# A change to a kernel

A Trainium2 kernel in raw Bass. Each change is traced through the code before it is run; then its result is given, and at the end why.

## The inputs

From the reference program:

~~~python
kernel_name = 'mk_prb_d1_jaxref_r4_6976b7'
~~~

The reference program's inputs, by name, type and shape:

~~~text
L0_attn_x: float32 [4, 2048, 256]
L0_attn_Wq: float32 [256, 1024]
L0_attn_Wk: float32 [256, 1024]
L0_attn_Wv: float32 [256, 512]
L0_attn_conv_q: float32 [1024, 4]
L0_attn_conv_k: float32 [1024, 4]
L0_attn_conv_v: float32 [512, 4]
L0_attn_Wb: float32 [256, 8]
L0_attn_Wa: float32 [256, 8]
L0_attn_A_log: float32 [8]
L0_attn_dt_bias: float32 [8]
L0_attn_Wg: float32 [256, 512]
L0_attn_norm_w: float32 [64]
L0_attn_Wo: float32 [512, 256]
L0_ffn_Wg: float32 [256, 8]
L0_ffn_W1: float32 [8, 256, 512]
L0_ffn_b1: float32 [8, 512]
L0_ffn_W2: float32 [8, 512, 256]
L0_ffn_b2: float32 [8, 256]
~~~

## The kernel

This version passes the check below. Parts that the changes do not touch are left out, as marked.

~~~python
from contextlib import ExitStack
import concourse.bass as bass
from concourse import mybir
ALU = mybir.AluOpType
ACT = mybir.ActivationFunctionType
F32 = mybir.dt.float32
BF16 = mybir.dt.bfloat16
I32 = mybir.dt.int32
AX_X = mybir.AxisListType.X
P = 128
GROUP = 4
GT = GROUP * P
# ... lines 13 to 17 left out
H = 8
DK = 128
DV = 64
TAPS = 4
QKV = 2 * H + H * DV // P
# ... lines 23 to 28 left out
LANES = 4
CT = P // LANES
LT = GROUP * CT
NSTAT = 4 + LANES
def bc(ap, axis, n):
    ap = ap.unsqueeze(axis)
    shape = list(ap.shape)
    shape[axis] = n
    return ap.to_broadcast(shape)
def col(t, i):
    return t[:, bass.ds(i, 1)]
def build(nc, x, Wq, Wk, Wv, cq, ck, cv, Wb, Wa, A_log, dt_bias, Wg, norm_w, Wo, Wr, W1, b1, W2, b2, out):
# ... lines 41 to 53 left out
    with ExitStack() as ctx:
        def sb(name, shape, dt=F32):
            return ctx.enter_context(nc.sbuf_tensor(name, shape, dt))
        keep = {
            "ident": sb("ident", [P, P]), "tri_q": sb("tri_q", [P, CT]), "tri_gt": sb("tri_gt", [P, P]),
            "ones": sb("ones", [P, P]),
            "slot": sb("slot", [P, NT, 2], I32),
            "wtop": sb("wtop", [P, NT, 2]),
            "tile_expert": sb("tile_expert", [1, MT], I32),
# ... lines 63 to 69 stand in the diff
            [(attention_params["wqkv"][:, :, a * P:b * P], w.rearrange("(c p) n -> p c n", p=P)) for a, b, w in
             ((0, H, Wq), (H, 2 * H, Wk), (2 * H, QKV, Wv))]
            + [(attention_params["cw"][:, a:b, :], w.rearrange("(c p) k -> p c k", p=P)) for a, b, w in
# ... lines 73 to 79 stand in the diff
                        expert_ctx.enter_context(nc.semaphore("moe_loaded_" + name)))
            expert_params = (
# ... lines 82 to 89 left out
def norm_and_route(nc, keep, dims, xf, Wr, Wb, Wa, A_log, dt_bias, xn_d, xnT_d, xg_d, stat_d, expert_params):
# ... lines 91 to 94 left out
    with ExitStack() as ctx:
        def sb(name, shape, dt=F32):
            return ctx.enter_context(nc.sbuf_tensor("route_" + name, shape, dt))
        def sem(name):
            return ctx.enter_context(nc.semaphore("route_" + name))
# ... lines 100 to 111 left out
        psT = ctx.enter_context(nc.psum_tensor("route_psT", [P, 2, DC, GT], F32))
        psL = ctx.enter_context(nc.psum_tensor("route_psL", [P, 2, 512], F32))
        psR = ctx.enter_context(nc.psum_tensor("route_psR", [P, 2, 512], F32))
# ... lines 115 to 120 left out
        consts, params, xn_made = sem("consts"), sem("params"), sem("xn_made")
# ... lines 122 to 127 left out
        step, a_step, mm_step, p_step = sem("route_step"), sem("route_exp"), sem("route_mm"), sem("route_iota")
# ... lines 129 to 131 left out
        NCONST = 12 + 2 * (LANES - 1) + LANES
# ... lines 133 to 183 left out
        def _(dve):
# ... lines 185 to 198 left out
            def scale(i, par):
# ... lines 200 to 234 left out
            def link(ins):
                n[0] += 1
                ins.then_inc(step, 1)
                dve.wait_ge(step, n[0])
# ... lines 239 to 312 left out
        def _(act):
# ... lines 314 to 333 left out
            for k in range(2 + LANES):
                act.wait_ge(mm_step, 2 + k)
                src = (psR[:, 0], psR[:, 1], psL[:, 0], psL[:, 1], psT[:, 0, 0], psT[:, 0, 1])[k]
# ... lines 337 to 383 left out
def experts(nc, keep, dims, expert_params, xn_d, xg_d, yg_d, attention_sources, attention_loaded):
    B, T, N, NT, NG, MT = dims
    ident, slot, tile_expert = keep["ident"], keep["slot"], keep["tile_expert"]
    with ExitStack() as ctx:
        def sb(name, shape, dt=F32):
            return ctx.enter_context(nc.sbuf_tensor("moe_" + name, shape, dt))
        def pair(name):
            return [ctx.enter_context(nc.psum_tensor(f"moe_{name}{i}", [P, 512], F32)) for i in range(2)]
        def sem(name):
            return ctx.enter_context(nc.semaphore("moe_" + name))
# ... lines 394 to 472 left out
        def _(act):
# ... lines 474 to 478 left out
            def step(cur, nxt, prev):
# ... lines 480 to 496 left out
        def _(dve):
# ... lines 498 to 501 left out
            def step(cur, nxt, prev):
# ... lines 503 to 518 left out
        def _(pe):
# ... lines 520 to 527 left out
            def step(cur, nxt, prev):
# ... lines 529 to 559 left out
def attention(nc, keep, dims, loaded_params, NPARAM, xf, xnT_d, yg_d, stat_d, of):
    B, T, N, NT, NG, MT = dims
    ident, tri_q, tri_gt = keep["ident"], keep["tri_q"], keep["tri_gt"]
    U = GROUP * H
    HU = U // 2
# ... lines 565 to 571 stand in the diff
    with ExitStack() as ctx:
        def sb(name, shape, dt=F32):
            return ctx.enter_context(nc.sbuf_tensor("att_" + name, shape, dt))
        wqkv, wg, wo, cw, nw, params = (loaded_params[n] for n in ("wqkv", "wg", "wo", "cw", "nw", "loaded"))
        identb = sb("identb", [P, P], BF16); negb = sb("negb", [P, HU, CT], BF16)
# ... lines 577 to 579 left out
        kT = sb("kT", [P, 2, H, GT]); qT = sb("qT", [P, H, GT]); vc = sb("vc", [P, VC, GT]); sq = sb("sq", [P, 2, 2, GT])
# ... lines 581 to 601 stand in the diff
        pS = ctx.enter_context(nc.psum_tensor("att_psS", [P, 2, 512], F32))
        pD, pE = pS[:, 0], pS[:, 1]
        norm_bank = pB[:, 1, :]
# ... lines 605 to 614 stand in the diff
        consts = ctx.enter_context(nc.semaphore("att_consts"))
        xt_loaded, xr_loaded, y_loaded, mst_loaded = (ctx.enter_context(nc.semaphore("att_" + n)) for n in ("xt_loaded", "xr_loaded", "y_loaded", "mst_loaded"))
        out_stored = [ctx.enter_context(nc.semaphore(f"att_out_stored{i}")) for i in range(2)]
# ... lines 618 to 624 stand in the diff
        def wait(eng, name, count):
            if not isinstance(count, int) or count + CREDIT > 0:
                eng.wait_ge(s[name], count + CREDIT)
        def apart(eng):
# ... lines 629 to 637 stand in the diff
                return qT[:, 2 * k:2 * k + 2, :]
            if k < H:
                return kT[:, par, 2 * k - H:2 * k - H + 2, :]
            return vc[:, 2 * (k - H):2 * (k - H) + 2, :]
        def pair_bank(j):
            return pA if j < KP or j % 2 else pC
        def by_lane(ap):
            return ap.rearrange("p (l t) -> p l t", l=LANES)
        def pair_by_lane(ap):
            return ap.rearrange("p h (l t) -> p h l t", l=LANES)
        def lane_rows(l):
            return slice(CT * l, CT * l + CT)
        def lane_cols(l, c):
            return slice(LT * l + CT * c, LT * l + CT * c + CT)
        def heads(ap):
            return ap.rearrange("p (h v) -> p h v", h=H)
# ... lines 654 to 657 left out
        def units(cp):
            return slice(HU * cp, HU * cp + HU)
# ... lines 660 to 704 left out
        def _(pe):
# ... lines 706 to 712 stand in the diff
                    last = MM(dst[lane_rows(l), :], columns[:, lane_cols(l, c)], ident[:, :], start=True, stop=True, tile_position=(0, CT * l))
                return last
            def project(m, j):
                if j == 0:
                    pe.wait_ge(xt_loaded, 16 * m + 16)
                    wait(pe, "qk_used", 2 * m)
                elif j < KP:
                    wait(pe, "taps_done", PAIRS * m + j)
                elif j == KP:
# ... lines 722 to 727 stand in the diff
                for h in range(2):
                    for c in range(DC):
                        last = MM(pair_bank(j)[:, h, :], wqkv[:, c, (2 * k + h) * P:(2 * k + h + 1) * P], xt[:, c, :], start=(c == 0), stop=(c == DC - 1))
                last.then_inc(s["proj_ready"], 1)
            def project_gate(m, c):
                if c == 0:
                    wait(pe, "oT_done", GROUP * m)
                elif c == 1:
                    wait(pe, "fin_done", GROUP * m)
                else:
                    wait(pe, "gate_done", GROUP * m + c - 1)
                for d in range(DC):
                    for l in range(LANES):
                        last = MM(token_bank(c)[lane_rows(l), :], xt[:, d, lane_cols(l, c)], wg[:, d, :], start=(d == 0), stop=(d == DC - 1),
                                  tile_position=(0, CT * l))
                last.then_inc(s["gate_ready"], 1)
            def norms(m, jj):
# ... lines 745 to 752 stand in the diff
                    last = MM(norm_bank[32 * i:32 * i + 32, :], sel[:, 32:64], sq[:, i // 2, i % 2, :], start=True, stop=True,
                              tile_position=(0, 32 * i))
                last.then_inc(s["norms_mm"], 1)
            def norms_turn(m, jj):
                wait(pe, "nrows_done", GROUP * m + jj + 1)
                for c in range(GROUP):
                    last = turn_lanes(norm_bank[:, c * P:(c + 1) * P], norm_rows, c)
                last.then_inc(s["ntr_ready"], 1)
            def decays(m, cp):
                wait(pe, "qg_ready", 2 * m + cp + 1)
                if cp == 0:
                    wait(pe, "norm_read", GROUP * m)
                else:
                    wait(pe, "dec_done", 2 * m + 1)
                MM(pB[:, 1, :], tri_gt[:, :], qg[:, :, :, :], start=True, stop=False)
# ... lines 768 to 781 stand in the diff
                wait(pe, "taps_done", PAIRS * (m + 1))
                for i in range(HU):
                    for l in range(LANES):
                        cols = lane_cols(l, 2 * cp + i // H)
# ... lines 786 to 788 left out
            def values(m, c):
                n = GROUP * m + c
                wait(pe, "silu_done", PAIRS * m + KP + VP)
                if c < 2:
                    wait(pe, "gate_done", GROUP * m + 3 + c)
                else:
                    wait(pe, "vr_done", n - 1)
                for j in range(VC):
                    last = turn_lanes(token_bank(c)[:, j * P:(j + 1) * P], vc[:, j, :], c)
                last.then_inc(s["vtr_ready"], 1)
# ... lines 799 to 806 stand in the diff
            def read_keys(m, par, c):
                n = GROUP * m + c
                if c == 0:
                    wait(pe, "taps_done", PAIRS * (m + 1))
                wait(pe, "s_done", n)
# ... lines 812 to 817 left out
            def read_queries(m, c):
                n = GROUP * m + c
                wait(pe, "oT_done", n - 1)
                for h in range(H):
                    for l in range(LANES):
# ... lines 823 to 829 stand in the diff
                apart(pe)
# ... lines 831 to 865 stand in the diff
                n = GROUP * m + c
                wait(pe, "o3_done", n + 1)
                if c + 1 < GROUP:
                    wait(pe, "t2_done", n + 2)
                else:
                    wait(pe, "s_done", n + 1)
                for j in range(VC):
                    last = TR(turned(c)[:, j * P:(j + 1) * P], O3[:, j * P:(j + 1) * P], ident[:, :])
                last.then_inc(s["otr_ready"], 1)
            def out(m, c):
                n = GROUP * m + c
                wait(pe, "oT_done", n + 1)
                wait(pe, "s_done", n + (2 if c + 1 < GROUP else 1))
                wait(pe, "fin_done", n)
                for j in range(VC):
                    last = MM(pE[:, 0:D], oT[:, j, :], wo[:, j, :], start=(j == 0), stop=(j == VC - 1))
# ... lines 882 to 913 stand in the diff
                decays(0, 0)
                project(0, 1)
                decays(0, 1)
                project(0, 2)
                norms(0, 0)
                project(0, 3)
                norms_turn(0, 0)
                after_keys(0, 0, None)
            def scan(m, par, f):
# ... lines 923 to 941 stand in the diff
                        norms(f, 0)
                    if more and c == 3:
                        norms_turn(f, 0)
# ... lines 945 to 953 left out
        def _(act):
# ... lines 955 to 958 left out
            A = nc.scalar.activation
            def tap3(m, par, j):
                wait(act, "proj_ready", PAIRS * m + j + 1)
                if j == 0:
                    wait(act, "ks_ready", GROUP * (m - 1))
                    wait(act, "ktok_ready", 2 * GROUP * (m - 1))
                if j == KP:
                    wait(act, "vtr_ready", GROUP * m)
# ... lines 967 to 987 stand in the diff
                wait(act, "silu_done", PAIRS * m + j + 1)
# ... lines 989 to 991 left out
                A(sq[:, i % 2], conv_dst(j, par), ACT.Square).then_inc(s["sq_ready"], 1)
            def norm_copy(m, jj):
                wait(act, "norms_mm", GROUP * m + jj + 1)
                A(norm_rows, norm_bank, ACT.Copy).then_inc(s["nrows_done"], 1)
            def silu_gate(m, c):
                wait(act, "gate_ready", GROUP * m + c + 1)
                wait(act, "o3_done", GROUP * m)
                A(gate[:, c, :], token_bank(c), ACT.Silu).then_inc(s["gate_done"], 1)
# ... lines 1000 to 1003 left out
            def tokens(m, par, c, g):
                n = GROUP * m + c
                if g == 0:
                    wait(act, "sup_ready", 2 * (n - 1))
                    act.wait_ge(mst_loaded, 16 * m + 16)
                wait(act, "ktok_ready", 2 * n + g + 1)
                for h in range(4 * g, 4 * g + 4):
                    last = A(ktok[:, c % 2, h, :], pB[:, 0, (h % 4) * P:(h % 4 + 1) * P], ACT.Copy, scale=mst[:, par, c, 3, h:h + 1])
                last.then_inc(s["ktok_done"], 1)
            def read(m, par, c):
                n = GROUP * m + c
                wait(act, "s_read", n + 1)
                wait(act, "o_sum", n)
# ... lines 1017 to 1022 stand in the diff
                wait(act, "wo_ready", n)
                A(oT[:, :, :], turned(c).rearrange("p (j n) -> p j n", j=VC), ACT.Copy).then_inc(s["oT_done"], 1)
            def after_keys(f, par, m):
                silu(f, par, 3)
                squares(f, par, 3)
                tap3(f, par, 4)
                if m is not None:
                    turn(m, 3)
                norm_copy(f, 1)
# ... lines 1032 to 1060 stand in the diff
                silu(0, 0, 0)
                squares(0, 0, 0)
                tap3(0, 0, 1)
# ... lines 1064 to 1072 left out
            def scan(m, par, f):
                more = f is not None
                other = 1 - par
                for c in range(GROUP):
                    if more and c == 3:
                        norm_copy(f, 0)
# ... lines 1079 to 1090 stand in the diff
                    if more and c < 2:
                        decays(f, other, c)
# ... lines 1093 to 1098 left out
        def _(dve):
            credits(dve, "vector")
            dve.wait_ge(params, 16 * NPARAM)
# ... lines 1102 to 1115 stand in the diff
                        late = by_lane(dst[:, h, :])[:, :, d:LT]
                        V.scalar_tensor_tensor(out=late, in0=by_lane(src[:, h, :])[:, :, 0:LT - d], scalar=cw[:, 2 * k + h, TAPS - 1 - d:TAPS - d],
# ... lines 1118 to 1125 stand in the diff
            def all_taps(m, par, j):
                for _ in taps(m, par, j):
                    pass
            def norm_group(m, jj):
                wait(dve, "ntr_ready", GROUP * m + jj + 1)
                a, r = (1, jj) if jj < 2 else (0, jj - 2)
                if jj == 0:
                    wait(dve, "knorm_done", m)
                if jj == 2:
                    wait(dve, "qscale_done", m)
                V.tensor_scalar(nkq[:, :, a, 4 * r:4 * r + 4], norm_bank.rearrange("p (c i s) -> p c i s", c=GROUP, i=4)[:, :, :, 0], L2_EPS, None,
                                ALU.add).then_inc(s["norm_read"], 1)
# ... lines 1138 to 1142 left out
                V.tensor_tensor(eps[:, par], rn[:, :, :], mst[:, par, :, 0, :], op=ALU.mult).then_inc(s["eps_done"], 1)
# ... lines 1144 to 1147 left out
                V.tensor_tensor(at, pA[:, cp, :].rearrange("p (u n) -> p u n", u=HU), at, op=ALU.mult).then_inc(s["qk_used"], 1)
            def values(m, c):
                n = GROUP * m + c
                wait(dve, "vtr_ready", n + 1)
                wait(dve, "knorm_done", m + 1)
                wait(dve, "r_done", GROUP * m)
                V.tensor_tensor(heads(vr[:, c, :]), heads(token_bank(c)), bc(knorm[:, c, :], 2, DV), op=ALU.mult).then_inc(s["vr_done"], 1)
# ... lines 1155 to 1179 stand in the diff
                    tmp = lane_t[:, 0:(31 - j) * j].rearrange("p (i j) -> p i j", j=j)
# ... lines 1181 to 1194 stand in the diff
            def residual(m, c):
                n = GROUP * m + c
                wait(dve, "ks_scaled", n + 1)
# ... lines 1198 to 1214 stand in the diff
                wait(dve, "aw_ready", n + 1)
                wait(dve, "t2_done", n + 1)
                wait(dve, "o3_done", n)
                V.tensor_tensor(O[:, :], pC[:, 0, :], t2[:, :], op=ALU.add).then_inc(s["o_sum"], 1)
# ... lines 1219 to 1224 left out
                V.scalar_tensor_tensor(out=xr[:, c, :], in0=yb[:, c, 0, :], scalar=wt[:, c, 0:1], in1=xr[:, c, :], op0=ALU.mult, op1=ALU.add).then_inc(s["acc1_done"], 1)
# ... lines 1226 to 1228 left out
                V.scalar_tensor_tensor(out=xr[:, c, :], in0=yb[:, c, 1, :], scalar=wt[:, c, 1:2], in1=xr[:, c, :], op0=ALU.mult, op1=ALU.add).then_inc(s["acc2_done"], 1)
            def squares_sum(m, c):
# ... lines 1231 to 1233 left out
                V.tensor_reduce(ss[:, :], heads(osq), op=ALU.add, axis=AX_X).then_inc(s["ss_done"], 1)
            def scale_out(m, c):
                n = GROUP * m + c
# ... lines 1237 to 1243 stand in the diff
                n = GROUP * m + c
                wait(dve, "acc2_done", n + 1)
                wait(dve, "wo_ready", n + 1)
                V.tensor_tensor(xr[:, c, :], pE[:, 0:D], xr[:, c, :], op=ALU.add).then_inc(s["fin_done"], 1)
            def after_keys(f, par, m):
# ... lines 1249 to 1273 stand in the diff
                for j in range(KP):
                    all_taps(0, 0, j)
                after_keys(0, 0, None)
            def scan(m, par, f):
                more = f is not None
                for c in range(GROUP):
                    read(m, par, c)
                    residual(m, c)
# ... lines 1282 to 1292 stand in the diff
                    if c:
                        out(m, c - 1)
# ... lines 1295 to 1301 left out
        def _(pool):
            credits(pool, "gpsimd")
            G = pool
            G.memset(identb[:, :], 0.0).then_inc(consts, 1)
            G.memset(half[:, :, :], 0.5).then_inc(consts, 1)
            G.memset(mhalf[:, :, :], -0.5).then_inc(consts, 1)
            G.memset(tails[:, :, :, :], 0.0).then_inc(consts, 1)
# ... lines 1309 to 1315 stand in the diff
            G.wait_ge(consts, NCONST)
            G.wait_ge(params, 16 * NPARAM)
            def tap_weight(d, w):
                return bc(cw[:, :, d:d + 1], 2, LANES).to_broadcast([P, QKV, LANES, w])
# ... lines 1320 to 1322 left out
                G.tensor_tensor(corr[:, :, :, 0:3], tails[:, :, :, 0:3], tap_weight(0, 3), op=ALU.mult).then_inc(s["corr_step"], 1)
                for d in (1, 2):
                    w = 3 - d
                    G.tensor_tensor(ctmp[:, :, :, 0:w], tails[:, :, :, d:3], tap_weight(d, w), op=ALU.mult).then_inc(s["corr_step"], 1)
# ... lines 1327 to 1332 left out
            def gather(m):
                wait(G, "acc2_done", GROUP * m)
                apart(G)
                G.tensor_copy(wt[:, :, :], keep["wtop"][:, bass.ds(GROUP * m, GROUP), :]).then_inc(s["wt_done"], 1)
                G.tensor_copy(sidx[:, :, :], keep["slot"][:, bass.ds(GROUP * m, GROUP), :]).then_inc(s["sidx_done"], 1)
                wait(G, "sidx_done", m + 1)
                apart(G)
# ... lines 1340 to 1358 stand in the diff
                G.tensor_tensor(knorm[:, :, :], nkq[:, :, 1, :], half[:, :, :], op=ALU.pow).then_inc(s["knorm_done"], 1)
            def query_powers(m):
                wait(G, "norm_read", GROUP * m + 4)
                G.tensor_tensor(qscale[:, :, :], nkq[:, :, 0, :], mhalf[:, :, :], op=ALU.pow).then_inc(s["qscale_done"], 1)
            def read(m, par, c):
                n = GROUP * m + c
                wait(G, "s_done", n)
                G.wait_ge(mst_loaded, 16 * m + 16)
                G.tensor_tensor(Sd[:, :, :].rearrange("p l (h v) -> p l h v", h=H), S[:, :, :].rearrange("p l (h v) -> p l h v", h=H),
                                bc(mst[:, par, c, 4:4 + LANES, :], 3, DV), op=ALU.mult).then_inc(s["sd_done"], 1)
# ... lines 1369 to 1375 stand in the diff
                n = GROUP * m + c
                wait(G, "ss_done", n + 1)
# ... lines 1378 to 1391 left out
                apart(G)
                G.tensor_scalar(fo[:, :], f1[:, :], DK ** -0.5, None, ALU.mult).then_inc(s["f_done"], 1)
# ... lines 1394 to 1404 stand in the diff
                decay_sums(0, 0, 0)
                decay_sums(0, 0, 1)
                after_keys(0, 0)
            def scan(m, par, f):
# ... lines 1409 to 1412 left out
                for c in range(GROUP):
# ... lines 1414 to 1419 stand in the diff
                if more:
# ... lines 1421 to 1440 left out
~~~

## The check

Each version is built for the chip and then run in the instruction-level simulator with its race detector on. The run must end, and the outputs must be finite and agree with the reference within bounds. A version can fail by a data race, a semaphore race, a deadlock, NaN or inf, wrong values, a read of memory that it has not written, or a refusal by the build. The simulator fills memory that was never written with NaN and refuses most reads of bytes that still belong to an earlier tile. The race detector takes semaphore waits and drains, with what follows from them, as order. Queue order serves between TensorE's matmuls and transposes, except in the row-tile case below; on another engine it does not order a compute instruction's write after an earlier compute instruction's read, whatever the distance. It also counts as data races, when nothing orders them, two engines on one PSUM bank and 32-partition quadrant, reads included; two matmuls from different row tiles of one tiling mode into one bank and quadrant; and two Pool instructions in which different Q7 cores both read or both write the same 16 partitions, the cores being counted from each operand's start partition. A wait on an engine's compute instruction covers its earlier compute instructions. Most reads of SBUF or PSUM bytes last written under another tensor's name are refused, padding included.

## Change 1, to the kernel above

~~~diff
--- before.py
+++ after.py
@@ -63,7 +63,7 @@
         }
         attention_params = {
             "wqkv": sb("att_wqkv", [P, DC, QKV * P]), "wg": sb("att_wg", [P, DC, H * DV]), "wo": sb("att_wo", [P, VC, D]),
-            "cw": sb("att_cw", [P, QKV, TAPS]), "nw": sb("att_nw", [P, DV]),
+            "cw": sb("att_cw", [P, QKV, TAPS]), "nw": sb("att_nw", [P, 1]),
             "loaded": ctx.enter_context(nc.semaphore("att_params")),
         }
         attention_sources = (
@@ -73,7 +73,8 @@
                ((0, H, cq), (H, 2 * H, ck), (2 * H, QKV, cv))]
             + [(attention_params["wg"][:, :, :], Wg.rearrange("(c p) n -> p c n", p=P)),
                (attention_params["wo"][:, :, :], Wo.rearrange("(c p) n -> p c n", p=P)),
-               (attention_params["nw"][:, :], norm_w.rearrange("(a n) -> a n", a=1).to_broadcast([P, DV]))])
+               (attention_params["nw"][0:DV, :], norm_w.rearrange("(n a) -> n a", a=1)),
+               (attention_params["nw"][DV:P, :], norm_w.rearrange("(n a) -> n a", a=1))])
         with ExitStack() as expert_ctx:
             def load(name, shape, source):
                 return (expert_ctx.enter_context(nc.sbuf_tensor("moe_" + name, shape, F32)), source,
@@ -565,7 +566,7 @@
     PAIRS = QKV // 2
     KP = H // 2
     VP = VC // 2
-    INVERT = 4 + 2 * 30
+    INVERT = 6 + 2 * 30
     HV = H * DV
     DONE = 16 * LANES
     assert U == 32 and CT == 32 and B == LANES and T == NG * LT
@@ -581,21 +582,20 @@
         tails = sb("tails", [P, QKV, LANES, 3]); corr = sb("corr", [P, QKV, LANES, 3]); ctmp = sb("ctmp", [P, QKV, LANES, 3])
         gate = sb("gate", [P, GROUP, HV])
         mst = sb("mst", [P, 2, GROUP, NSTAT, H]); wt = sb("wt", [P, GROUP, 2]); sidx = sb("sidx", [P, GROUP, 2], I32)
-        nkq = sb("nkq", [P, GROUP, 2, H]); rn = sb("rn", [P, GROUP, H]); eps = sb("eps", [P, 2, GROUP, H])
+        nkq = sb("nkq", [P, GROUP, 2, H]); eps_lane = sb("eps_lane", [P, CT]); rn = sb("rn", [P, GROUP, H]); eps = sb("eps", [P, 2, GROUP, H])
         knorm = sb("knorm", [P, GROUP, H]); qscale = sb("qscale", [P, GROUP, H])
         qg = sb("qg", [P, 2, H, CT])
-        Y = sb("Y", [P, 2, U, CT]); AT = sb("AT", [P, 2, U, CT])
+        Y = sb("Y", [P, U, CT]); AT = sb("AT", [P, 2, U, CT])
         lanes = sb("lanes", [P, 2, CT, CT]); vr = sb("vr", [P, GROUP, HV]); ktok = sb("ktok", [P, 2, H, P])
         S = sb("S", [P, LANES, HV]); Sd = sb("Sd", [P, LANES, HV])
         passing = sb("passing", [P, 2, HV]); ks, osq = passing[:, 0], passing[:, 1]
-        R = sb("R", [P, HV]); W1s = sb("Wp", [P, HV])
+        R = sb("R", [P, HV]); W = sb("W", [P, H, LANES, DV])
         t2 = sb("t2", [P, HV]); O = sb("O", [P, HV]); O3 = sb("O3", [P, HV])
         ss = sb("ss", [P, H]); f1 = sb("f1", [P, H]); f2 = sb("f2", [P, H]); f3 = sb("f3", [P, H]); f4 = sb("f4", [P, H]); fo = sb("fo", [P, H])
         oT = sb("oT", [P, VC, P]); yb = sb("yb", [P, GROUP, 2, D]); xr = sb("xr", [P, GROUP, D])
         lane_n, lane_x = lanes[:, 0], lanes[:, 1]
         lane_t = R[:, 0:256]
         norm_rows = sq[:, 1, 1, :]
-        oldest = passing
         pA = ctx.enter_context(nc.psum_tensor("att_psA", [P, 2, 512], F32))
         pB = ctx.enter_context(nc.psum_tensor("att_psB", [P, 2, 512], F32))
         pC = ctx.enter_context(nc.psum_tensor("att_psC", [P, 2, 512], F32))
@@ -605,10 +605,10 @@
         names = {
             "tensor": "proj_ready gate_ready norms_mm ntr_ready dexp_ready kk_ready qk_ready vtr_ready ktok_ready "
                       "ks_ready s_read w_ready aw_ready sup_ready otr_ready wo_ready",
-            "scalar": "tap3_done silu_done sq_ready nrows_done old_ready gate_done dec_done ktok_done t2_done oT_done",
-            "vector": "tap taps_done tails_done norm_read rn_done eps_done kk_used y_made qk_used vr_done elim "
-                      "ks_scaled r_done w1_done o_sum s_half s_done ss_done o2_done o3_done acc1_done acc2_done fin_done",
-            "gpsimd": "wt_done sidx_done corr_step corr_done qg_ready old_added gatew_done knorm_done "
+            "scalar": "tap3_done tails_done silu_done sq_ready nrows_done gate_done dec_done ktok_done w_spread t2_done oT_done",
+            "vector": "tap taps_done norm_read rn_done eps_done kk_used y_made qk_used vr_done elim "
+                      "ks_scaled r_done o_sum s_half s_done ss_done o2_done o3_done acc1_done acc2_done fin_done",
+            "gpsimd": "wt_done sidx_done corr_step corr_done qg_ready knorm_done "
                       "qscale_done sd_done osq_done f_step f5_done f_done",
         }
         s = {n: ctx.enter_context(nc.semaphore("att_" + n)) for group in names.values() for n in group.split()}
@@ -618,7 +618,7 @@
         block = ctx.enter_context(nc.Block())
         passed = ctx.enter_context(nc.semaphore("att_passed"))
         masks = ctx.enter_context(nc.semaphore("att_masks"))
-        NCONST = 9
+        NCONST = 11
         def credits(eng, which):
             for n in names[which].split():
                 eng.sem_inc(s[n], CREDIT)
@@ -629,9 +629,7 @@
             eng.sem_inc(passed, 1)
         ORDER = list(range(H // 2, H)) + list(range(H, PAIRS)) + list(range(H // 2))
         NORMED = list(range(KP)) + list(range(KP + VP, PAIRS))
-        SHARED = list(range(7, PAIRS))
-        NS = len(SHARED)
-        tap_ops = [2 * (TAPS - 2) if j in SHARED else 2 * (TAPS - 1) for j in range(PAIRS)]
+        TAP_OPS = 2 * (TAPS - 1)
         def conv_dst(j, par):
             k = ORDER[j]
             if k < H // 2:
@@ -706,7 +704,7 @@
             credits(pe, "tensor")
             pe.wait_ge(params, 16 * NPARAM)
             pe.wait_ge(consts, NCONST)
-            pe.wait_ge(masks, 1)
+            pe.wait_ge(masks, 2)
             MM, TR = nc.tensor.matmul, nc.tensor.transpose
             def turn_lanes(dst, columns, c):
                 for l in range(LANES):
@@ -722,6 +720,8 @@
                     wait(pe, "o_sum", GROUP * m)
                     wait(pe, "t2_done", GROUP * m)
                     wait(pe, "oT_done", GROUP * m - 1)
+                elif j == KP + 1:
+                    wait(pe, "kk_used", 2 * m + 2)
                 else:
                     wait(pe, "taps_done", PAIRS * m + j - 1)
                 k = ORDER[j]
@@ -745,8 +745,6 @@
                 wait(pe, "sq_ready", 2 * GROUP * m + 2 * jj + 2)
                 if jj == 0:
                     wait(pe, "dec_done", 2 * m + 2)
-                elif jj == 2:
-                    wait(pe, "kk_used", 2 * m + 2)
                 else:
                     wait(pe, "norm_read", GROUP * m + jj)
                 for i in range(4):
@@ -768,14 +766,10 @@
                 MM(pB[:, 1, :], identb[:, :], negb[:, :, :], start=False, stop=True).then_inc(s["dexp_ready"], 1)
             def keys(m, par, cp):
                 wait(pe, "silu_done", PAIRS * m + KP)
-                if cp == 0:
-                    wait(pe, "ktok_done", 2 * GROUP * m)
-                else:
-                    wait(pe, "norm_read", GROUP * m + 2)
                 for i in range(HU):
                     for l in range(LANES):
                         kc = kT[:, par, i % H, lane_cols(l, 2 * cp + i // H)]
-                        last = MM(pB[lane_rows(l), cp, CT * i:CT * i + CT], kc, kc, start=True, stop=True, tile_position=(0, CT * l))
+                        last = MM(pA[lane_rows(l), cp, CT * i:CT * i + CT], kc, kc, start=True, stop=True, tile_position=(0, CT * l))
                 last.then_inc(s["kk_ready"], 1)
             def queries(m, par, cp):
                 wait(pe, "silu_done", PAIRS * (m + 1))
@@ -799,8 +793,6 @@
             def tokens(m, par, c, g):
                 n = GROUP * m + c
                 wait(pe, "ktok_done", 2 * n + g)
-                if c == 0 and g == 0:
-                    wait(pe, "kk_used", 2 * m + 1)
                 for h in range(4):
                     last = turn_lanes(pB[:, 0, h * P:(h + 1) * P], kT[:, par, 4 * g + h, :], c)
                 last.then_inc(s["ktok_ready"], 1)
@@ -823,7 +815,7 @@
                         last = MM(pC[lane_rows(l), 1, DV * h:DV * h + DV], qT[:, h, lane_cols(l, c)], S[:, l, DV * h:DV * h + DV],
                                   start=True, stop=True, tile_position=(0, CT * l))
                 last.then_inc(s["s_read"], 1)
-            def solve(m, par, c):
+            def solve(m, c):
                 n = GROUP * m + c
                 wait(pe, "elim", INVERT * (m + 1))
                 wait(pe, "r_done", n + 1)
@@ -831,35 +823,31 @@
                 for h in range(H):
                     for l in range(LANES):
                         r = lane_rows(l)
-                        last = MM(pC[r, 0, DV * h:DV * h + DV], Y[r, par, c * H + h, :], R[r, DV * h:DV * h + DV],
+                        last = MM(pC[r, 0, DV * h:DV * h + DV], Y[r, c * H + h, :], R[r, DV * h:DV * h + DV],
                                   start=True, stop=True, tile_position=(CT * l, CT * l))
                 last.then_inc(s["w_ready"], 1)
             def apply_state(m, c, two):
                 n = GROUP * m + c
+                wait(pe, "w_spread", 2 * n + two + 1)
                 if two == 0:
-                    wait(pe, "w1_done", n + 1)
                     wait(pe, "ktok_done", 2 * n + 2)
                     wait(pe, "fin_done", n - 1 if c else n)
                     wait(pe, "s_done", n)
                     wait(pe, "vr_done", GROUP * (m + 1))
                 else:
                     wait(pe, "s_half", n + 1)
-                apart(pe)
                 for h in range(H):
-                    for i in range(2):
-                        l = 2 * two + i
-                        r = lane_rows(l)
-                        last = MM(pS[:, i, DV * h:DV * h + DV], ktok[r, c % 2, h, :], W1s[r, DV * h:DV * h + DV],
-                                  start=True, stop=True, tile_position=(CT * l, 0))
+                    last = MM(pS[:, h // 4, 2 * DV * (h % 4):2 * DV * (h % 4) + 2 * DV], ktok[:, c % 2, h, :], W[:, h, 2 * two:2 * two + 2, :],
+                              start=True, stop=True)
                 last.then_inc(s["sup_ready"], 1)
             def apply_scores(m, par, c):
                 n = GROUP * m + c
-                wait(pe, "w1_done", n + 1)
+                wait(pe, "w_spread", 2 * n + 2)
                 apart(pe)
                 for h in range(H):
                     for l in range(LANES):
                         r = lane_rows(l)
-                        last = MM(pC[r, 0, DV * h:DV * h + DV], AT[r, par, c * H + h, :], W1s[r, DV * h:DV * h + DV],
+                        last = MM(pC[r, 0, DV * h:DV * h + DV], AT[r, par, c * H + h, :], W[r, h, l, :],
                                   start=True, stop=True, tile_position=(CT * l, CT * l))
                 last.then_inc(s["aw_ready"], 1)
             def turn(m, c):
@@ -882,32 +870,34 @@
                 last.then_inc(s["wo_ready"], 1)
             def after_keys(f, par, m):
                 project(f, 4)
+                keys(f, par, 0)
+                keys(f, par, 1)
                 if m is not None:
                     turn(m, 3)
                 norms(f, 1)
-                project(f, 5)
                 norms_turn(f, 1)
                 if m is not None:
                     out(m, 3)
-                keys(f, par, 0)
-                keys(f, par, 1)
+                project(f, 5)
                 project_gate(f, 0)
+                tokens(f, par, 0, 0)
+                project_gate(f, 1)
+                tokens(f, par, 0, 1)
                 project(f, 6)
-                project_gate(f, 1)
-                tokens(f, par, 0, 0)
+                tokens(f, par, 1, 0)
+                project_gate(f, 2)
+                tokens(f, par, 1, 1)
                 project(f, 7)
-                project_gate(f, 2)
-                tokens(f, par, 0, 1)
+                project_gate(f, 3)
                 project(f, 8)
-                project_gate(f, 3)
+                values(f, 0)
+                values(f, 1)
+                project(f, 9)
                 norms(f, 2)
-                project(f, 9)
                 norms_turn(f, 2)
-                for c in range(GROUP):
-                    values(f, c)
-                norms(f, 3)
+                values(f, 2)
+                values(f, 3)
                 queries(f, par, 0)
-                norms_turn(f, 3)
                 queries(f, par, 1)
             def first():
                 project(0, 0)
@@ -923,19 +913,23 @@
                 more = f is not None
                 for c in range(GROUP):
                     read_keys(m, par, c)
-                    if c + 1 < GROUP:
+                    if c in (1, 2):
                         tokens(m, par, c + 1, 0)
                     if more:
                         project(f, c)
                     read_queries(m, c)
-                    solve(m, par, c)
-                    if c + 1 < GROUP:
+                    solve(m, c)
+                    if c == 0:
+                        norms(m, 3)
+                    if c in (1, 2):
                         tokens(m, par, c + 1, 1)
-                    if c:
-                        turn(m, c - 1)
                     apply_state(m, c, 0)
                     apply_scores(m, par, c)
                     apply_state(m, c, 1)
+                    if c == 0:
+                        norms_turn(m, 3)
+                    else:
+                        turn(m, c - 1)
                     if more and c < 2:
                         decays(f, c)
                     if more and c == 2:
@@ -967,21 +961,13 @@
                 if j == KP + VP:
                     wait(act, "s_read", GROUP * m)
                 dst = conv_dst(j, par)
+                wait(act, "corr_done", m + 1)
+                A(tails[:, 2 * ORDER[j]:2 * ORDER[j] + 2, :, :], pair_by_lane(pair_bank(j)[:, :, :])[:, :, :, LT - 3:LT], ACT.Copy).then_inc(s["tails_done"], 1)
                 for h in range(2):
                     last = A(dst[:, h, :], pair_bank(j)[:, h, :], ACT.Copy, scale=cw[:, 2 * ORDER[j] + h, TAPS - 1:TAPS])
                 last.then_inc(s["tap3_done"], 1)
-            def oldest_tap(m, j):
-                wait(act, "old_added", NS * m + SHARED.index(j))
-                wait(act, "r_done", GROUP * m)
-                wait(act, "ss_done", GROUP * m)
-                for h in range(2):
-                    last = A(by_lane(oldest[:, h, :])[:, :, 0:LT - 3], by_lane(pair_bank(j)[:, h, :])[:, :, 0:LT - 3], ACT.Copy,
-                             scale=cw[:, 2 * ORDER[j] + h, 0:1])
-                last.then_inc(s["old_ready"], 1)
             def silu(m, par, j):
                 wait(act, "taps_done", PAIRS * m + j + 1)
-                if j in SHARED:
-                    wait(act, "old_added", NS * m + SHARED.index(j) + 1)
                 A(conv_dst(j, par), conv_dst(j, par), ACT.Silu).then_inc(s["silu_done"], 1)
             def squares(m, par, j):
                 i = NORMED.index(j)
@@ -1017,6 +1003,17 @@
                 for h in range(H):
                     last = A(t2[:, DV * h:DV * h + DV], pC[:, 1, DV * h:DV * h + DV], ACT.Copy, scale=mst[:, par, c, 2, h:h + 1])
                 last.then_inc(s["t2_done"], 1)
+            def spread(m, c):
+                n = GROUP * m + c
+                wait(act, "w_ready", n + 1)
+                for two in range(2):
+                    wait(act, "sup_ready", 2 * n - 1 + two)
+                    if two == 0:
+                        wait(act, "aw_ready", n)
+                    for l in (2 * two, 2 * two + 1):
+                        r = lane_rows(l)
+                        last = A(W[r, :, l, :], heads(pC[r, 0, :]), ACT.Copy)
+                    last.then_inc(s["w_spread"], 1)
             def turn(m, c):
                 n = GROUP * m + c
                 wait(act, "otr_ready", n + 1)
@@ -1032,29 +1029,27 @@
                 tap3(f, par, 5)
                 silu(f, par, 4)
                 silu_gate(f, 0)
+                tokens(f, par, 0, 0)
+                silu_gate(f, 1)
+                tokens(f, par, 0, 1)
                 tap3(f, par, 6)
-                silu_gate(f, 1)
-                tokens(f, par, 0, 0)
+                tokens(f, par, 1, 0)
+                silu_gate(f, 2)
+                tokens(f, par, 1, 1)
                 silu(f, par, 5)
                 tap3(f, par, 7)
-                silu_gate(f, 2)
-                tokens(f, par, 0, 1)
+                silu_gate(f, 3)
                 silu(f, par, 6)
                 squares(f, par, 6)
-                oldest_tap(f, 7)
                 tap3(f, par, 8)
-                silu_gate(f, 3)
                 silu(f, par, 7)
                 squares(f, par, 7)
-                oldest_tap(f, 8)
+                tap3(f, par, 9)
                 norm_copy(f, 2)
-                tap3(f, par, 9)
                 silu(f, par, 8)
                 squares(f, par, 8)
-                oldest_tap(f, 9)
                 silu(f, par, 9)
                 squares(f, par, 9)
-                norm_copy(f, 3)
             def first():
                 tap3(0, 0, 0)
                 decays(0, 0, 0)
@@ -1079,12 +1074,15 @@
                     if more and c:
                         silu(f, other, c - 1)
                         squares(f, other, c - 1)
-                    if c + 1 < GROUP:
+                    if c in (1, 2):
                         tokens(m, par, c + 1, 0)
                     if more:
                         tap3(f, other, c)
+                    spread(m, c)
                     read(m, par, c)
-                    if c + 1 < GROUP:
+                    if c == 0:
+                        norm_copy(m, 3)
+                    if c in (1, 2):
                         tokens(m, par, c + 1, 1)
                     if c:
                         turn(m, c - 1)
@@ -1102,14 +1100,13 @@
             dve.wait_ge(consts, NCONST)
             V = nc.vector
             V.tensor_scalar(negb[:, :, :], bc(tri_q[:, :], 1, HU), -1.0, -NEG, ALU.add, ALU.mult).then_inc(masks, 1)
+            V.tensor_scalar(wo[:, :, :], wo[:, :, :], nw[:, 0:1], None, ALU.mult).then_inc(masks, 1)
             def taps(m, par, j):
-                i = sum(tap_ops) * m + sum(tap_ops[:j])
+                i = TAP_OPS * (PAIRS * m + j)
                 k = ORDER[j]
                 wait(dve, "tap3_done", PAIRS * m + j + 1)
-                if j in SHARED:
-                    wait(dve, "old_ready", NS * m + SHARED.index(j) + 1)
                 dst, src = conv_dst(j, par), pair_bank(j)
-                for d in range(1, 1 + tap_ops[j] // 2):
+                for d in range(1, TAPS):
                     for h in range(2):
                         if d > 1:
                             wait(dve, "tap", i + 2 * (d - 2) + h + 1)
@@ -1118,8 +1115,7 @@
                                                in1=late, op0=ALU.mult, op1=ALU.add).then_inc(s["tap"], 1)
                         yield
                 wait(dve, "corr_done", m + 1)
-                V.tensor_copy(tails[:, 2 * k:2 * k + 2, :, :], pair_by_lane(src[:, :, :])[:, :, :, LT - 3:LT]).then_inc(s["tails_done"], 1)
-                wait(dve, "tap", i + tap_ops[j])
+                wait(dve, "tap", i + TAP_OPS)
                 head = pair_by_lane(dst)[:, :, :, 0:3]
                 V.tensor_tensor(head, head, corr[:, 2 * k:2 * k + 2, :, :], op=ALU.add).then_inc(s["taps_done"], 1)
                 yield
@@ -1155,25 +1151,26 @@
             def keys(m, par, cp):
                 wait(dve, "kk_ready", 2 * m + cp + 1)
                 wait(dve, "dec_done", 2 * m + cp + 1)
-                wait(dve, "w_ready", GROUP * (m - 1))
-                V.tensor_tensor(Y[:, par, units(cp), :], pB[:, cp, :].rearrange("p (u n) -> p u n", u=HU), AT[:, par, units(cp), :],
+                wait(dve, "w_ready", GROUP * m)
+                V.tensor_tensor(Y[:, units(cp), :], pA[:, cp, :].rearrange("p (u n) -> p u n", u=HU), AT[:, par, units(cp), :],
                                 op=ALU.mult).then_inc(s["kk_used"], 1)
             def scale_keys(m, par, cp):
                 wait(dve, "kk_used", 2 * m + cp + 1)
                 wait(dve, "eps_done", m + 1)
-                y = Y[:, par, units(cp), :]
+                y = Y[:, units(cp), :]
                 V.tensor_tensor(y, y, bc(eps[:, par, :, :].rearrange("p c h -> p (c h)")[:, units(cp)], 2, CT), op=ALU.mult).then_inc(s["y_made"], 1)
             def invert(m, par, others):
                 step = [0]
                 def link(ins):
                     step[0] += 1
                     ins.then_inc(s["elim"], 1)
-                    if step[0] % 2:
+                    if step[0] % 3:
                         next(others, None)
                     wait(dve, "elim", INVERT * m + step[0])
                 wait(dve, "y_made", 2 * (m + 1))
-                wait(dve, "w_ready", GROUP * m)
-                link(V.transpose(lane_n[:, :, :], Y[:, par].rearrange("p u i -> p i u")))
+                V.transpose(eps_lane[:, :], eps[:, par, :, :].rearrange("p c h -> p (c h)")).then_inc(s["elim"], 1)
+                step[0] += 1
+                link(V.transpose(lane_n[:, :, :], Y[:, :, :].rearrange("p u i -> p i u")))
                 link(V.tensor_scalar(lane_x[:, :, :], lane_n[:, :, :], -1.0, None, ALU.mult))
                 link(V.memset(lane_x[:, :, :].rearrange("p i j -> p (i j)")[:, 0:1024:33], 1.0))
                 for j in range(1, 31):
@@ -1181,14 +1178,14 @@
                     link(V.tensor_tensor(tmp, lane_n[:, j + 1:32, j:j + 1].to_broadcast([P, 31 - j, j]),
                                          lane_x[:, j:j + 1, 0:j].to_broadcast([P, 31 - j, j]), op=ALU.mult))
                     link(V.tensor_tensor(lane_x[:, j + 1:32, 0:j], lane_x[:, j + 1:32, 0:j], tmp, op=ALU.subtract))
-                V.transpose(Y[:, par].rearrange("p u i -> p i u"), lane_x[:, :, :]).then_inc(s["elim"], 1)
+                link(V.tensor_tensor(lane_x[:, :, :], lane_x[:, :, :], bc(eps_lane[:, :], 2, CT), op=ALU.mult))
+                V.transpose(Y[:, :, :].rearrange("p u i -> p i u"), lane_x[:, :, :]).then_inc(s["elim"], 1)
                 assert step[0] + 1 == INVERT
                 for _ in others:
                     pass
             def read(m, par, c):
                 n = GROUP * m + c
                 wait(dve, "ks_ready", n + 1)
-                wait(dve, "old_added", NS * (m + 1))
                 dve.wait_ge(mst_loaded, 16 * m + 16)
                 wait(dve, "r_done", n)
                 V.tensor_tensor(heads(ks), heads(pC[:, 0, :]), bc(mst[:, par, c, 2, :], 2, DV), op=ALU.mult).then_inc(s["ks_scaled"], 1)
@@ -1198,17 +1195,13 @@
                 wait(dve, "vr_done", n + 1)
                 wait(dve, "w_ready", n)
                 V.tensor_tensor(R[:, :], vr[:, c, :], ks, op=ALU.subtract).then_inc(s["r_done"], 1)
-            def solve(m, par, c):
-                n = GROUP * m + c
-                wait(dve, "w_ready", n + 1)
-                wait(dve, "aw_ready", n)
-                V.tensor_tensor(heads(W1s[:, :]), heads(pC[:, 0, :]), bc(eps[:, par, c, :], 2, DV), op=ALU.mult).then_inc(s["w1_done"], 1)
             def apply_state(m, c, two):
                 n = GROUP * m + c
                 wait(dve, "sup_ready", 2 * n + two + 1)
                 wait(dve, "sd_done", n + 1)
                 wait(dve, "s_read", n + 1)
-                V.tensor_tensor(S[:, 2 * two:2 * two + 2, :], pS[:, :, :], Sd[:, 2 * two:2 * two + 2, :],
+                new, old = (t[:, 2 * two:2 * two + 2, :].rearrange("p l (h v) -> p h l v", h=H) for t in (S, Sd))
+                V.tensor_tensor(new, pS[:, :, :].rearrange("p b (h l v) -> p (b h) l v", l=2, v=DV), old,
                                 op=ALU.add).then_inc(s["s_done" if two else "s_half"], 1)
             def apply_scores(m, c):
                 n = GROUP * m + c
@@ -1237,7 +1230,7 @@
                 wait(dve, "f_done", n + 1)
                 V.tensor_tensor(heads(O[:, :]), heads(O[:, :]), bc(fo[:, :], 2, DV), op=ALU.mult).then_inc(s["o2_done"], 1)
                 wait(dve, "o2_done", n + 1)
-                wait(dve, "gatew_done", n + 1)
+                wait(dve, "gate_done", n + 1)
                 wait(dve, "otr_ready", n)
                 V.tensor_tensor(O3[:, :], O[:, :], gate[:, c, :], op=ALU.mult).then_inc(s["o3_done"], 1)
             def out(m, c):
@@ -1249,25 +1242,28 @@
                 if m is not None:
                     scale_out(m, 3)
                 norm_group(f, 0)
-                all_taps(f, par, 4)
+                keys(f, par, 0)
+                keys(f, par, 1)
                 norm_group(f, 1)
                 key_stats(f, par)
-                keys(f, par, 0)
-                keys(f, par, 1)
                 scale_keys(f, par, 0)
                 scale_keys(f, par, 1)
                 if m is not None:
                     out(m, 3)
                 def others():
-                    for j in range(5, 9):
+                    for j in range(4, 8):
                         yield from taps(f, par, j)
-                    norm_group(f, 2)
-                    yield from taps(f, par, 9)
-                    for c in range(GROUP):
+                    for c in (0, 1):
                         values(f, c)
                         yield
+                    yield from taps(f, par, 8)
+                    norm_group(f, 2)
+                    yield
+                    for c in (2, 3):
+                        values(f, c)
+                        yield
+                    yield from taps(f, par, 9)
                 invert(f, par, others())
-                norm_group(f, 3)
                 queries(f, par, 0)
                 queries(f, par, 1)
             def first():
@@ -1282,11 +1278,12 @@
                     if c:
                         scale_out(m, c - 1)
                     expert_rows(m, c)
-                    solve(m, par, c)
                     expert_rows_2(m, c)
                     apply_state(m, c, 0)
                     apply_scores(m, c)
                     apply_state(m, c, 1)
+                    if c == 0:
+                        norm_group(m, 3)
                     squares_sum(m, c)
                     if more:
                         all_taps(f, 1 - par, c)
@@ -1309,7 +1306,9 @@
             G.memset(S[:, 0:2, :], 0.0).then_inc(consts, 1)
             G.memset(S[:, 2:4, :], 0.0).then_inc(consts, 1)
             G.memset(sel[:, :], 0.0).then_inc(consts, 1)
-            G.wait_ge(consts, 7)
+            G.memset(W[:, 0:4, :, :], 0.0).then_inc(consts, 1)
+            G.memset(W[:, 4:8, :, :], 0.0).then_inc(consts, 1)
+            G.wait_ge(consts, 9)
             G.memset(sel[:, 32:33], 1.0).then_inc(consts, 1)
             G.affine_select(out=identb[:, :], in_=identb[:, :], compare_op=ALU.not_equal, fill=1.0, base=0,
                             pattern=[[-1, P]], channel_multiplier=1).then_inc(consts, 1)
@@ -1340,19 +1339,11 @@
                 for c in range(GROUP):
                     for k in range(2):
                         G.indirect_dma_start(yb[:, c, k, :], None, yg_d[:, :], bass.IndirectOffsetOnAxis(ap=sidx[:, c, k:k + 1], axis=0)).then_inc(y_loaded, 16)
-            def weigh_gate(m, c):
-                wait(G, "gate_done", GROUP * m + c + 1)
-                G.tensor_tensor(heads(gate[:, c, :]), heads(gate[:, c, :]), bc(nw[:, :], 1, H), op=ALU.mult).then_inc(s["gatew_done"], 1)
             def decay_sums(m, par, cp):
                 G.wait_ge(mst_loaded, 16 * m + 16)
                 wait(G, "dexp_ready", 2 * m + cp)
                 G.tensor_tensor(qg[:, :, :, :], bc(bc(tri_q[:, :], 1, H), 1, 2), bc(mst[:, par, 2 * cp:2 * cp + 2, 1, :], 3, CT),
                                 op=ALU.mult).then_inc(s["qg_ready"], 1)
-            def add_oldest(m, j):
-                wait(G, "old_ready", NS * m + SHARED.index(j) + 1)
-                wait(G, "taps_done", PAIRS * m + j + 1)
-                dst = pair_by_lane(conv_dst(j, 0))[:, :, :, 3:LT]
-                G.tensor_tensor(dst, dst, pair_by_lane(oldest[:, :, :])[:, :, :, 0:LT - 3], op=ALU.add).then_inc(s["old_added"], 1)
             def key_powers(m):
                 wait(G, "norm_read", GROUP * m + 2)
                 wait(G, "vr_done", GROUP * m)
@@ -1369,7 +1360,6 @@
             def squares(m, c):
                 n = GROUP * m + c
                 wait(G, "o_sum", n + 1)
-                wait(G, "old_added", NS * (m + 1))
                 wait(G, "ss_done", n)
                 G.tensor_tensor(osq, O[:, :], O[:, :], op=ALU.mult).then_inc(s["osq_done"], 1)
             def factor(m, c):
@@ -1394,11 +1384,6 @@
             def after_keys(f, par):
                 gather(f)
                 key_powers(f)
-                for c in range(GROUP):
-                    weigh_gate(f, c)
-                for j in SHARED:
-                    add_oldest(f, j)
-                query_powers(f)
                 read(f, par, 0)
             def first():
                 halo(0)
@@ -1414,6 +1399,8 @@
                     squares(m, c)
                     if c < 3:
                         read(m, par, c + 1)
+                    if c == 0:
+                        query_powers(m)
                     factor(m, c)
                     if more and c == 0:
                         decay_sums(f, 1 - par, 1)
~~~

### Trace

1. The diff, in order.
   - `nw` shrinks to [P,1] and is loaded by two DMAs. `INVERT` becomes 66.
   - `eps_lane` is new, `Y` loses its parity, `W1s` becomes `W` [P,H,LANES,DV], and `oldest` goes.
   - `tails_done` moves to scalar, `w_spread` is new, and the `old_*`, `gatew_done` and `w1_done` names go. `NCONST` becomes 11, and all pairs take 6 tap ops.
   - PE: `masks` 2; key scores go to pA; project 5 waits on `kk_used`; `apply_state` runs at K=128 over `W`; `after_keys` and `scan` are reordered, with norms 3 in the scan.
   - ACT: tails copy and `spread`. DVE: `wo` is scaled, `eps` is folded into the inverse, and state is added in a new layout. Pool: `W` memsets, and `query_powers` moves into the scan.

2. Is the norm weight still right? `wo` row p of chunk j is value index 128j+p, so its v is p % 64. The DMAs put norm_w[p % 64] in both halves of `nw`. The weight multiplies after the RMS sum and is linear through the gate, so it may sit in `wo`. DVE scales after `params`; PE waits `masks` 2. The definition of NPARAM is left out.

3. Constants. Pool increments `consts` for identb, half, mhalf, tails, two S, sel and two W, which is 9 and matches `G.wait_ge(consts, 9)`. The sel column and the affine select make 11. `W` is fully zeroed under its own name before PE passes NCONST, and `spread` needs `w_ready`.

4. Elimination count: eps transpose 1, Y transpose 2, negate 3, memset 4, 60 loop links to 64, multiply 65, transpose 66. The assert sees 65+1. The first `link` waits 66m+2, which covers the eps transpose.

5. Does eps land on the right index? `eps_lane[32l+u, t]` = eps of token t, unit u. `lane_x[u,i,k]` is X[i,k], and `bc(eps_lane, 2, CT)` varies with i. The final Y[k,u,i] is therefore eps_i·X[i,k], and PE contracts over k with R. That equals the old eps times the product. The next writes of `eps_lane` and `lane_x` follow waits on `elim`.

6. With a single `Y`, can block f overwrite what block m needs? `keys` waits `w_ready` 4f, so all four solves of m have finished. `lane_t` in R is covered by the same wait.

7. Key scores in pA. Before them pair 3 is in pA. PE waits `silu_done` 10m+4, and silu 3 waits `taps_done`, behind which lie the ACT reads and DVE taps. Project 4 uses pC. Project 5 returns to pA after `kk_used` 2m+2; queries wait for all taps. No two engines meet in a pA bank.

8. Tails on ACT. `corr_done` m+1 precedes the write, so Pool has read the old tails. DVE no longer writes them. Suspicion: ACT now needs corr before `spread(0)`, so a halo placed behind Pool's `squares(m,0)` would deadlock. Four lines between Pool's `def scan` and its loop are left out, and the printed loop body holds no halo call; only the lines before the loop or after it can. DVE's `all_taps(f,0)` in trip 0 already needs corr before the scan ends, so a halo after the loop would have stopped the passing code. It stands before the loop and waits on nothing of trip 0 there as far as the printed lines show.

9. Tap counts: i = 6(10m+j); for j=9, m=0 the base is 54, the d=3 waits reach 58, and the final one is 60. Each d adds two increments, which agrees.

10. `spread` and `W`. For n=0 the `sup_ready` counts are -1 and 0; for n=5 they are 9 and 10, with `aw_ready` 5. sup 9 is n=4's first half reading lanes 0,1; 10 is its second. Both readers are finished before rewriting. The first half's matmul reads lanes 0,1 while ACT writes lanes 2,3, at disjoint bytes. ACT reads pC bank 0 and PE writes pS; `apply_scores` writes pC bank 0 only after `w_spread` 2n+2, when ACT has finished.

11. State product. Off-diagonal blocks of `W` are zero, so K=128 gives each lane's own sum. Head h goes to bank h//4, columns 128(h%4) to +128; h=7 ends at 512. DVE reads (b h) l v with strides 128, 64, 1, and S in h l v order with 64, 512, 1. One input is PSUM, which the Trainium skill's PSUM page permits. The row-tiled solve wrote pC rather than pS, and `apply_state` now runs at K=128, so no row-tile pair is left in a pS bank.

12. Tokens in `after_keys`. The sequence is c0g0, c0g1, c1g0, c1g1, then c=2 in trip 1 and c=3 in trip 2: eight per block, as counted. ktok slot 1 at n=4f+1 waits `sup_ready` 8f, so the c=3 reader is done. pB bank 0 now has only tokens, ordered by `ktok_done`.

13. Norms 3. PE waits `sq_ready` 8m+8 and `norm_read` 4m+3, then ACT copies, PE turns, and DVE reads after `s_done`. `decays(f,0)` waits `norm_read` 4f, exactly that fourth read. Pool's powers come before `factor(m,0)`. Rewriting qscale follows DVE's `scale_out(m-1,3)`, which waited `f_done`. The squares wait is left out, but ACT's `squares(f,0)` follows `norm_copy(m,3)`, which waited for the norms matmul. For `squares(f,1)`, its project(f,1) comes after PE's turn in trip 0, so its tap and silu chain follows that turn by PE issue; the completion wait itself is in the left-out lines.

14. Cycles in `after_keys`. PE project 6 needs taps 4, project 7 taps 5, project 8 taps 6, then values 0 and 1; DVE reaches values after taps 7, whose project 7 is already issued. Project 9 needs taps 7, and DVE blocks on taps 8 only for tap3 8. Norms 2 needs squares 7, reached after silu 7. DVE norm 2 precedes values 2, 3 as on PE. No cycle.

15. Moved `turn(c-1)`: it waits `t2_done` for c, and `read_queries(c+1)` waits its `oT_done`. ACT's turn waits only PE, which waits `s_half` from DVE. DVE's `scale_out(c-1)` precedes and, of the turns, needs only that of c-2. This closes.

16. Space: W +6144, Y -4096, nw -252, eps_lane +128, net +1924 bytes. The total includes left-out buffers and cannot be formed; some build risk stays.

17. The riskiest new access is ACT's rewrite of `W`, closed by `wait(act, "sup_ready", 2 * n - 1 + two)` with `aw_ready` n. No fault is found, so a pass is forecast, with space and unseen waits as the residue.

Verdict before the run: it passes the check (chance of passing: 80 in 100).

### Result

The version passed the check. It also gave the right result on a Trainium2 chip.

## Why change 1 passed

A near version failed with a data race:

~~~text
PsumBankConflict: PSUM bank conflict (core 0): DVE READ(att_psA) and the earlier Activation READ(att_psA) both use PSUM bank 0, partitions 0-31, and nothing orders them: the earlier instruction is Activation instruction #747 and engine DVE is only synchronized with Activation instructions through #746.
Prior Instruction I-8055 : ACT Activation wait:S[att_corr_done]>=5 out=[dt.float32@att_tails_set+96:[[240, 128], [1, 24]]] in=[dt.float32@att_psA_set+125:[[1024, 128], [128, 8], [1, 3]], 0, 1, 0] func=ActivationFunctionType.Copy  update:S[att_tails_done]++1
[cut]
~~~

From that version to this one:

~~~diff
--- before.py
+++ after.py
@@ -962,9 +962,9 @@
                     wait(act, "s_read", GROUP * m)
                 dst = conv_dst(j, par)
+                wait(act, "corr_done", m + 1)
+                A(tails[:, 2 * ORDER[j]:2 * ORDER[j] + 2, :, :], pair_by_lane(pair_bank(j)[:, :, :])[:, :, :, LT - 3:LT], ACT.Copy).then_inc(s["tails_done"], 1)
                 for h in range(2):
                     last = A(dst[:, h, :], pair_bank(j)[:, h, :], ACT.Copy, scale=cw[:, 2 * ORDER[j] + h, TAPS - 1:TAPS])
                 last.then_inc(s["tap3_done"], 1)
-                wait(act, "corr_done", m + 1)
-                A(tails[:, 2 * ORDER[j]:2 * ORDER[j] + 2, :, :], pair_by_lane(pair_bank(j)[:, :, :])[:, :, :, LT - 3:LT], ACT.Copy).then_inc(s["tails_done"], 1)
             def silu(m, par, j):
                 wait(act, "taps_done", PAIRS * m + j + 1)
@@ -1116,5 +1116,4 @@
                         yield
                 wait(dve, "corr_done", m + 1)
-                wait(dve, "tails_done", PAIRS * m + j + 1)
                 wait(dve, "tap", i + TAP_OPS)
                 head = pair_by_lane(dst)[:, :, :, 0:3]
~~~

The most fragile place is the tails copy that moved to ACT. It reads `pair_bank(j)`, the PSUM banks that DVE's `taps` also read, and two engines' reads of one bank and quadrant need an order. In the passing version the copy is issued before the two scaled copies, and `last.then_inc(s["tap3_done"], 1)` sits on the last of those. DVE's `wait(dve, "tap3_done", PAIRS * m + j + 1)` therefore covers it, because a wait on an engine's compute instruction covers its earlier compute instructions (the check's rule).

The near version issued the copy after `tap3_done`. DVE waited for `tails_done` only after the tap loop, so its tap reads were not ordered with the copy. The message matches. I-8055 increments `att_tails_done` and reads `att_psA` at +125, which is LT-3 with LT = 128. Its output offset 96 is 8·12, hence `ORDER[j]` = 4 and j = 0. It is Activation #747, while DVE is synchronized only through #746, likely the last scaled copy.

With the copy in front, DVE's separate `tails_done` wait is unnecessary. PE's later overwrite follows `taps_done`, which lies behind the same wait. The skill's PSUM page says that ScalarE and VectorE reads together on one bank and quadrant raise PSUM_COLLISION on trn2. The near version on a chip: not run.

The trace in hindsight. The forecast was right. The decisive order is missing, though: step 8 treats the tails copy only for its write into `tails` and for a deadlock over `corr_done`. It does not test the copy's PSUM read against DVE's tap reads. Step 7 covers pA only around the key scores, and step 17 names the rewrite of `W` as the riskiest access. Steps 10 to 15 do close real risks, and the recounts hold: 66 elimination steps, `sup_ready` 9 and 10 for n=5, and a net 1924 bytes. Step 8 rests on left-out lines for the place of the halo, and step 13 partly does for the squares wait. The result settles both of these doubts, and the space doubt of step 16.

To carry over. When a PSUM read moves to another engine, check that it is ordered with the other reader of that bank, reads against reads included, for instance by being issued before the compute instruction whose semaphore releases that reader. A wait placed after that reader's loop comes too late.
